# A change to a kernel

A Trainium2 kernel in raw Bass. Each change is traced through the code before it is run; then its result is given, and at the end why.

## The inputs

From the reference program:

~~~python
kernel_name = 'mk_gnn_ffn_d1_gnn_r8_03ea4a'
~~~

The reference program's inputs, by name, type and shape:

~~~text
x: float32 [1250, 1024]
src: int32 [20000]
dst: int32 [20000]
L0_gnn_W: float32 [1024, 1024]
L0_gnn_b: float32 [1024]
L0_ffn_router_w: float32 [8, 1024]
L0_ffn_router_b: float32 [8]
L0_ffn_w1: float32 [8, 512, 1024]
L0_ffn_b1: float32 [8, 512]
L0_ffn_w2: float32 [8, 1024, 512]
L0_ffn_b2: float32 [8, 1024]
L0_ffn_ln_w: float32 [1024]
L0_ffn_ln_b: float32 [1024]
~~~

## The kernel

This version passes the check below. Parts that the changes do not touch are left out, as marked.

~~~python
from contextlib import ExitStack
import concourse.bass as bass
from concourse import mybir
from concourse.alu_op_type import AluOpType as ALU
F32 = mybir.dt.float32
F16 = mybir.dt.float16
F8 = mybir.dt.float8e4
I32 = mybir.dt.int32
U32 = mybir.dt.uint32
ACT = mybir.ActivationFunctionType
AXX = mybir.AxisListType.X
ds = bass.ds
P = 128
N = 1250
NT = -(-N // P)
NP = NT * P
D = 1024
DK = D // P
HALF = 512
E = 20000
EP = P
ET = -(-E // EP)
BIG = 1000.0
NE = 8
FF = 512
FK = FF // P
PIECES = 8
STAGES = 4
NW = 4 * NT
# ... lines 30 to 36 left out
SPLIT = 4096
# ... lines 38 to 44 left out
NORM_GROUPS = (0,), (1,), (2,), (3, 4, 5), (6, 7, 8, 9)
QUARTERS = 4
AGAIN = 4
WSCALE = 256.0
EPS1 = 1e-5
EPS2 = 1e-12
CT = 3
CH = CT * P
CPE = -(-N // CH)
CAP = CPE * CH
NROW = NP + CH
MAXC = NE + 2 * N // CH + 2
# ... lines 57 to 62 left out
BASE = 336
# ... lines 64 to 67 left out
FIRST = 0, 1
FIRST_CH = len(FIRST) * P
FIRST_TILES = 7
PLAN = 32
EARLY = 4
# ... lines 73 to 77 left out
class Steps:
    def __init__(self, eng, sem):
        self.eng, self.sem, self.base, self.k = eng, sem, 0, 0
    def enter(self, base):
        self.base, self.k = base, 0
    def did(self, ins):
        self.k += 1
        ins.then_inc(self.sem, 1)
    def wait(self):
        self.eng.wait_ge(self.sem, self.base + self.k)
    def link(self, ins):
        self.did(ins)
        self.wait()
def build(nc, x, src, dst, dst_rows, wst, b, router_w, router_b, b1, b2, ln_w, ln_b,
          x2_rows, cw_rows, acc_rows, slot_table, out):
    ctx = ExitStack()
    with ctx:
        def sb(name, shape, dt):
            return ctx.enter_context(nc.sbuf_tensor(name, shape, dt))
        def sem(name):
            return ctx.enter_context(nc.semaphore(name))
# ... lines 99 to 113 left out
        ident16 = sb("ident16", [P, P], F16)
        ones16 = sb("ones16", [P, P], F16)
# ... lines 116 to 121 stand in the diff
        edges_i = sb("edges_i", [EP, 2 * ET], I32)
        src_i = edges_i[:, 0:ET]
        dst_i = edges_i[:, ET:]
        slot_no16 = edges_i[:, 0:CH // 2].bitcast(F16)
# ... lines 126 to 171 left out
        xn = work[:, 0:D]
        x2t = work[:, D:2 * D].bitcast(F16)
        xs = work[:, 2 * D:3 * D].bitcast(F16)
# ... lines 175 to 182 left out
        mv = sb("mv", [P, 2], F32)
        std = sb("std", [P, 2], F32)
        rstd = sb("rstd", [P, 1], F32)
# ... lines 186 to 190 left out
        lasts_i = sb("lasts_i", [1, 4], I32)
        hold = sb("hold", [P, 2], F32)
# ... lines 193 to 204 left out
        oh_all = sb("oh_all", [P, NT * 2 * NE], F32)
# ... lines 206 to 216 left out
        cnt = sb("cnt", [1, NE], F32)
        scan = sb("scan", [1, 4, 2 * NE], F32)
# ... lines 219 to 221 left out
        last_chunk = sb("last_chunk", [1, 1], I32)
# ... lines 223 to 226 left out
        plans_f = sb("plans_f", [1, NE], F32)
        plans = sb("plans", [1, NE], I32)
        chunk_i = sb("chunk_i", [1, MAXC], F32)
        chunk_skip = ranges[:].bitcast(F32).rearrange("o (c e) -> o c e", e=NE)
        chunk_f = sb("chunk_f", [1, MAXC], F32)
        chunk_ups = chunk_i[:].bitcast(I32)
        chunk_downs = chunk_f[:].bitcast(I32)
        chunk_at = sb("chunk_at", [1, MAXC], I32)
        gap_e = sb("gap_e", [P, NT], F32)
        wt = edges_i[:, CH // 2:CH // 2 + 2 * NT].bitcast(F32)
        cw = sb("cw", [P, NT * NE], F32)
        cw2 = sb("cw2", [P, NT * NE], F32)
        b1t = sb("b1t", [P, NE * FK], F32)
# ... lines 240 to 242 left out
        ids_known = edges_i[:, CH // 2 + 2 * NT:CH // 2 + 2 * NT + CT]
        ids_sum = edges_i[:, CH // 2 + 2 * NT + CT:CH // 2 + 2 * NT + 2 * CT].bitcast(F32)
# ... lines 245 to 250 left out
        y32 = counts[:, at:at + FK * CH]
        at += FK * CH
        y_hi = counts[:, at:at + FK * CH // 2].bitcast(F16)
        at += FK * CH // 2
        y_lo = counts[:, at:at + FK * CH // 2].bitcast(F16)
# ... lines 256 to 265 left out
        e_hi = [w[:, 0:PIECES * D] for w in (wbuf0, wbuf1)]
        e_lo = [w[:, PIECES * D:2 * PIECES * D] for w in (wbuf0, wbuf1)]
# ... lines 268 to 277 left out
        ps = ctx.enter_context(nc.psum_tensor("ps", [P, 8 * HALF], F32))
        def bank(i, n=1):
            return ps[:, i * HALF:(i + n) * HALF]
# ... lines 281 to 288 left out
        agg_ps = [bank(0, 2), bank(2, 2)]
        x2t_ps = [bank(4 + h)[:].bitcast(F16) for h in range(2)]
        router_ps = bank(6)
# ... lines 292 to 299 stand in the diff
        down_ps = [bank(6), bank(7)]
        act_step5 = sem("act_step5")
# ... lines 302 to 307 left out
        chunks_done = sem("chunks_done")
        consts_done = sem("consts_done")
# ... lines 310 to 315 stand in the diff
        lo_read = sem("lo_read")
        lo_turned = sem("lo_turned")
# ... lines 318 to 320 left out
        cw_done = sem("cw_done")
# ... lines 322 to 328 left out
        down_read = sem("down_read")
        dst_rows_in = sem("dst_rows_in")
        dve_step = sem("dve_step")
        dve_step3 = sem("dve_step3")
# ... lines 333 to 338 left out
        first_turned = sem("first_turned")
        first_up_done = sem("first_up_done")
        first_gelu_done = sem("first_gelu_done")
        first_ids_done = sem("first_ids_done")
        third_id_done = sem("third_id_done")
        slot_hot_done = sem("slot_hot_done")
        slot_hot_used = sem("slot_hot_used")
        gap_done = sem("gap_done")
        gap_exp = sem("gap_exp")
        gelu_done = sem("gelu_done")
# ... lines 349 to 362 left out
        plans_done = sem("plans_done")
# ... lines 364 to 369 left out
        router_done = sem("router_done")
# ... lines 371 to 390 left out
        var_done = sem("var_done")
# ... lines 392 to 398 left out
        x2_first_stored = sem("x2_first_stored")
        x2_stored = sem("x2_stored")
        x2t_done = sem("x2t_done")
        x2t_hi_done = sem("x2t_hi_done")
        x2t_lo_done = sem("x2t_lo_done")
# ... lines 404 to 407 left out
        xn_done = sem("xn_done")
        xrest_in = sem("xrest_in")
        xs_done = sem("xs_done")
        xs_hi_done = sem("xs_hi_done")
# ... lines 412 to 415 left out
        y_lo_done = sem("y_lo_done")
# ... lines 417 to 421 left out
        y_lo_first = sem("y_lo_first")
# ... lines 423 to 432 left out
        def stored(eng, r):
            eng.wait_ge(x2_first_stored, 16 * min(r, FIRST_TILES))
            eng.wait_ge(x2_stored, 16 * r + 16 * max(r - FIRST_TILES, 0))
# ... lines 436 to 439 left out
        def extra_steps(eng, w):
            first = eng.value_load(ranges[0:1, w:w + 1], min_val=0, max_val=ET - 1)
            steps = eng.value_load(ranges[0:1, NW + w:NW + w + 1], min_val=0, max_val=SPLIT ** 2 - 1)
# ... lines 443 to 445 left out
        def _(pool):
# ... lines 447 to 474 left out
            g.iota(slot_ids[:], [[0, NE * CPE], [1, CT]], base=0, channel_multiplier=CT).then_inc(table_in, 1)
            g.memset(zero_row, 0.0).then_inc(spare_in, 1)
            def columns(m):
                for w in range(4 * m, 4 * m + 4):
                    first = pool.value_load(ranges[0:1, w:w + 1], min_val=0, max_val=ET - 1)
# ... lines 480 to 483 left out
            g.tensor_tensor(bias_lo[0:1, :], bias_row, bias2[0:1, :], ALU.subtract).then_inc(bias_lo_done, 1)
# ... lines 485 to 489 left out
            def split_lo(q, hi, lo):
                s = q % STAGES
                cs = slice(q % PIECES * D, (q % PIECES + 1) * D)
                pool.wait_ge(w_hi_done, q + 1)
                g.tensor_tensor(lo[:, cs], stage[:, s * D:(s + 1) * D], hi[:, cs], ALU.subtract).then_inc(w_lo_done, 1)
            def xs_lo(m):
                pool.wait_ge(xs_hi_done, m + 1)
                g.tensor_tensor(xs[:, D:], xn, xs[:, 0:D], ALU.subtract).then_inc(xs_done, 1)
            def gather_first(i, ids, tiles):
                g.indirect_dma_start(out=gx0[i], out_offset=None, in_=x2_rows[0:CH + tiles * P, :],
                                     in_offset=bass.IndirectOffsetOnAxis(ap=ids[:, i:i + 1].bitcast(U32), axis=0)
                                     ).then_inc(gathered[i] if i in FIRST else third_in, 16)
# ... lines 502 to 528 stand in the diff
                    g.indirect_dma_start(out=cw_next[:, i * NE:(i + 1) * NE], out_offset=None, in_=cw_rows,
                                         in_offset=bass.IndirectOffsetOnAxis(ap=ids[:, i:i + 1].bitcast(U32), axis=0)
# ... lines 531 to 536 left out
            def chunk_ids(c, into):
                no = pool.value_load(chunk_at[0:1, ds(c, 1)], min_val=0, max_val=NE * CPE - 1)
                st4.did(g.tensor_copy(into[:], slot_ids[:, ds(no * CT, CT)]))
                st4.wait()
                settle(pool)
            pool.wait_ge(table_loaded, 16)
            pool.wait_ge(chunks_done, 1)
# ... lines 544 to 551 left out
            def chunk(c, ahead=None, last=False):
# ... lines 553 to 556 left out
                else:
# ... lines 558 to 560 left out
                    pool.sem_inc(rows_added, 1)
# ... lines 562 to 698 left out
        def _(act):
# ... lines 700 to 811 left out
            def hs_hi(m):
                a.activation(hs[:, ds(m * 2 * D, D)], t[:, ds(m * D, D)], ACT.Copy,
                             scale=dis[:, ds(m, 1)]).then_inc(hs_hi_done, 1)
# ... lines 815 to 821 left out
            a.activation(rw_hi[:], rw[:], ACT.Copy, scale=WSCALE).then_inc(rw_hi_done, 1)
            def turn_copied(p):
                act.wait_ge(first_done, p + 1)
                a.activation(x4[:, p * 4 * CH:(p + 1) * 4 * CH].rearrange("p (b c) -> p b c", c=CH)[:, :, 0:FIRST_CH],
                             first_ps[p % 2].rearrange("p (b c) -> p b c", c=FIRST_CH), ACT.Copy).then_inc(first_turned, 1)
# ... lines 827 to 831 left out
            def x2t_hi(r):
                act.wait_ge(x2t_done, r + 1)
                act.wait_ge(router_done, r)
                a.activation(x2t[:, 0:D], x2t_ps[0], ACT.Copy).then_inc(x2t_hi_done, 1)
            for r in range(NT):
                if r >= 1:
# ... lines 838 to 855 stand in the diff
            act.dma_start(b2_row[0], b2[0:1, :].rearrange("o d -> (o d)").partition_broadcast(P)).then_inc(b2_in[0], 16)
            act.sem_inc(gelu_done, FK)
            act.sem_inc(x4_turned, DK + 2)
            def turned(c, j):
                act.wait_ge(x4_done, c * DK + (j + 1))
                a.activation(x4[:, j * 2 * CH:(j + 1) * 2 * CH], x4_ps[j % 2], ACT.Copy).then_inc(x4_turned, 1)
            def piece_hi(e, j, split):
                s = j % STAGES
                act.wait_ge(stage_in[s], (e + 2) * (16 * PIECES // STAGES) + 16 * (j // STAGES + 1))
                a.activation(split[:, j * D:(j + 1) * D], stage[:, s * D:(s + 1) * D], ACT.Copy,
# ... lines 866 to 875 stand in the diff
            for q in range(2):
                third_copied(q)
            def chunk(c, e, split, first=False, last=False):
                if split is not None and not first:
                    for j in range(EARLY):
                        piece_hi(e, j, split)
                for f in range(FK):
                    act.wait_ge(up_done, c * FK + (f + 1))
                    settle(act)
                    if first:
                        a.activation(y32[:, f * CH + FIRST_CH:(f + 1) * CH], third_up_ps[f], ACT.Gelu, bias=b1t[:, f:f + 1],
                                     scale=1.0 / WSCALE).then_inc(gelu_done, 1)
                        continue
                    a.activation(y32[:, f * CH:(f + 1) * CH], up_ps[f], ACT.Gelu, bias=b1t[:, ds(e * FK + f, 1)],
                                 scale=1.0 / WSCALE).then_inc(gelu_done, 1)
                if last:
# ... lines 892 to 899 stand in the diff
                              ).then_inc(b2_in[1 - h], 16)
            def expert(e, h, split):
                plan = act.value_load(plans[0:1, ds(e, 1)], min_val=0, max_val=PLAN ** 2 * 4 - 1)
                c0, c1 = plan // (4 * PLAN), plan // 4 % PLAN
# ... lines 904 to 922 left out
            act.wait_ge(plans_done, 1)
# ... lines 924 to 955 left out
        def _(dve):
# ... lines 957 to 1179 left out
            def hs_lo(m):
                dve.wait_ge(hs_hi_done, m + 1)
                v.scalar_tensor_tensor(hs[:, ds(m * 2 * D + D, D)], t[:, ds(m * D, D)], dis[:, ds(m, 1)],
                                       hs[:, ds(m * 2 * D, D)], ALU.mult, ALU.subtract).then_inc(hs_lo_done, 1)
# ... lines 1184 to 1189 left out
            v.scalar_tensor_tensor(rw_lo[:], rw[:], WSCALE, rw_hi[:], ALU.mult, ALU.subtract).then_inc(rw_lo_done, 1)
            st3.link(v.tensor_scalar(first_slot[:], first_slot[:], float(P), None, ALU.mult))
            st3.link(v.tensor_copy(carry[:], first_slot[:]))
            def x2t_lo(r):
                dve.wait_ge(x2t_done, r + 1)
                dve.wait_ge(router_done, r)
                v.tensor_copy(x2t[:, D:], x2t_ps[1]).then_inc(x2t_lo_done, 1)
            def add_agg(r):
# ... lines 1198 to 1200 left out
                for n in range(2):
                    cs = slice(r * D + n * HALF, r * D + (n + 1) * HALF)
                    dve.wait_ge(agg_done, 2 * r + n + 1)
# ... lines 1204 to 1228 stand in the diff
                st3.link(v.max(top[:], logits[:]))
                st3.did(v.tensor_scalar(gap[:, r:r + 1], top[:, 1:2], top[:, 0:1], None, ALU.subtract))
                st3.link(v.max_index(top_i[:], top[:], logits[:]))
                st3.link(v.tensor_copy(top_f[:], top_i[:, 0:2]))
                for n in range(2):
                    ins = v.tensor_scalar(choice(r)[:, n * NE:(n + 1) * NE], expert_no[:], top_f[:, n:n + 1], None,
                                          ALU.is_equal)
                    ins.then_inc(mask_done, 1)
            def number_slots(r):
                dve.wait_ge(rank_done, r + 1)
                st3.did(v.tensor_tensor(chosen[:], choice(r)[:, 0:1], choice(r)[:, NE:NE + 1], ALU.add))
                st3.link(v.tensor_tensor(slot_of[:], rank_ps[:, 0:NE], carry[:], ALU.add))
                if r >= 2:
                    dve.wait_ge(slot_hot_used, r - 1)
                first = 0 if r < FIRST_TILES else FIRST_CH
                v.tensor_scalar(slot_hot[r % 2][:, first:], slot_no16[:, first:], slot_of[:, 0:1], chosen[:],
                                ALU.is_equal, ALU.mult).then_inc(slot_hot_done, 1)
            def place_slots(r):
                st3.link(v.tensor_tensor(slot_pick[:].rearrange("p (n e) -> p n e", n=2),
# ... lines 1248 to 1257 stand in the diff
                v.scalar_tensor_tensor(slots[:, 2 * r:2 * r + 2], slot_i[:], -float(P * CPT - 1), slot_m[:],
                                       ALU.mult, ALU.add).then_inc(slots_done, 1)
# ... lines 1260 to 1263 left out
                else:
                    st3.link(v.tensor_tensor(carry[:], rank_ps[:, NE:2 * NE], carry[:], ALU.add))
                    if r == FIRST_TILES - 1:
                        st3.link(v.tensor_scalar(carry[:, 0:1], carry[:, 0:1], float(FIRST_CH), None, ALU.max))
                    st3.did(v.tensor_scalar(last_ends[:, r:r + 1], carry[0:1, NE - 1:NE], -float((NE - 1) * CAP * P), None,
                                            ALU.add))
# ... lines 1270 to 1334 stand in the diff
                dve.wait_ge(cw_in, c * (16 * CT) + 16 * CT)
                v.tensor_copy(cw_chunk[:], cw_next[:]).then_inc(cw_copied, 1)
# ... lines 1337 to 1339 left out
            def piece_lo(e, j, split):
                hi, lo = split
                s = j % STAGES
# ... lines 1343 to 1360 stand in the diff
                v.scalar_tensor_tensor(o, down_ps[k % 2], 1.0 / WSCALE, b2_row[h][:, k % 2 * HALF:(k % 2 + 1) * HALF],
                                       ALU.mult, ALU.add).then_inc(down_read, 1)
            def weigh_rows(c, k, e):
                o = y_out[k // 2][:, k % 2 * HALF:(k % 2 + 1) * HALF]
                dve.wait_ge(down_read, c * (2 * CT) + (k + 3))
                ins = v.tensor_scalar(o, o, cw_chunk[:, ds(k // 2 * NE + e, 1)], None, ALU.mult)
                if k % 2:
                    ins.then_inc(y_ready, 1)
            def rows_out(c, e):
# ... lines 1370 to 1396 stand in the diff
                    piece_lo(0, EARLY + k - 4, split)
                rows_out(0, 0)
# ... lines 1399 to 1412 stand in the diff
                for k in range(2 * CT):
                    evict(c, k, h)
# ... lines 1415 to 1425 left out
            LINKS4 = FK
            def expert(e, h, pair, split):
# ... lines 1428 to 1437 left out
                else:
                    chunk(c0, e, h, split)
# ... lines 1440 to 1446 stand in the diff
            st3.link(v.tensor_scalar(needs_f[:], last_ends[:], 0.0, 1.0, ALU.is_gt, ALU.add))
            for i in range(1, CT):
                st3.link(v.scalar_tensor_tensor(needs_f[:], last_ends[:], float(i * P), needs_f[:], ALU.is_gt, ALU.add))
# ... lines 1450 to 1464 left out
            for n, tiles in enumerate(LAST_GROUPS):
# ... lines 1466 to 1473 left out
                st5.wait()
                for r in own:
                    st5.did(v.bn_aggr(mv5[:, r, :], stats5[:, r, :]))
                st5.wait()
# ... lines 1478 to 1501 left out
        def _(pe):
# ... lines 1503 to 1686 left out
            def turn2(r):
                pe.wait_ge(xs_done, NT + r + 1)
                pe.wait_ge(x2t_hi_done, r)
                pe.wait_ge(x2t_lo_done, r)
                for h in range(2):
                    for j in range(DK):
                        ins = nc.tensor.transpose(x2t_ps[h][:, j * P:(j + 1) * P], xs[:, h * D + j * P:h * D + (j + 1) * P],
                                                  ident16[:])
                ins.then_inc(x2t_done, 1)
            def route(r):
                pe.wait_ge(x2t_hi_done, r + 1)
                pe.wait_ge(x2t_lo_done, r + 1)
                pe.wait_ge(mask_done, 2 * r)
                if r == 0:
                    pe.wait_ge(rw_lo_done, 1)
                o = router_ps[:, 0:NE]
                for k in range(DK):
                    hi, lo, ws = slice(k * P, (k + 1) * P), slice(D + k * P, D + (k + 1) * P), slice(k * NE, (k + 1) * NE)
                    mm(o, x2t[:, hi], rw_hi[:, ws], start=(k == 0), stop=False)
                    mm(o, x2t[:, hi], rw_lo[:, ws], start=False, stop=False)
                    ins = mm(o, x2t[:, lo], rw_hi[:, ws], start=False, stop=(k == DK - 1))
                ins.then_inc(router_done, 1)
            def rank(r):
                pe.wait_ge(mask_done, 2 * r + 2)
                pe.wait_ge(slots_done, r)
                first, second = choice(r)[:, 0:NE], choice(r)[:, NE:2 * NE]
# ... lines 1713 to 1721 left out
            def number(r):
                pe.wait_ge(slot_hot_done, r + 1)
                for i in range(CT) if r < FIRST_TILES else range(len(FIRST), CT):
                    ins = mm(ids_ps[:, i, r:r + 1], slot_hot[r % 2][:, i * P:(i + 1) * P], token16[:, r:r + 1],
                             start=True, stop=True)
                ins.then_inc(slot_hot_used, 1)
            def turn_first(p):
# ... lines 1729 to 1735 stand in the diff
                    for h in range(2):
                        for i in FIRST:
                            at = (j % 2 * 2 + h) * FIRST_CH + i * P
                            ins = nc.tensor.transpose(first_ps[p % 2][:, at:at + P],
                                                      gx0[i].bitcast(F16)[:, h * D + j * P:h * D + (j + 1) * P], ident16[:])
                ins.then_inc(first_done, 1)
            def first_products(j, f):
                ws = slice(j * FF + f * P, j * FF + (f + 1) * P)
                x_hi, x_lo = [x4[:, at:at + FIRST_CH] for at in (2 * j * CH, (2 * j + 1) * CH)]
                o = first_up_ps[f]
                mm(o, e_hi[0][:, ws], x_hi, start=(j == 0 and f % 2 == 0), stop=False, skip_group_check=True)
                mm(o, e_hi[0][:, ws], x_lo, start=False, stop=False, skip_group_check=True)
                return mm(o, e_lo[0][:, ws], x_hi, start=False, stop=(j == DK - 1), skip_group_check=True)
            def up_first(j):
# ... lines 1750 to 1759 stand in the diff
                        for h in range(2):
                            at = (j % (DK // 2) * 2 + h) * P
# ... lines 1762 to 1764 left out
            def up_third():
                for js in [(j,) for j in range(DK - 3)] + [(DK - 3, DK - 2, DK - 1)]:
                    pe.wait_ge(third_turned, js[-1] // (DK // 2) + 1)
                    for f in range(FK):
# ... lines 1769 to 1775 left out
                        if js[-1] == DK - 1:
                            ins.then_inc(up_done, 1)
            pe.wait_ge(count_hi_read, NG * COUNTS_BY_PE)
# ... lines 1779 to 1820 stand in the diff
                pe.wait_ge(x4_turned, c * DK + (j + 1))
                for i in range(CT):
                    if j == 0:
                        pe.wait_ge(gathered[i], c * 16 + (16 if i in FIRST else 0))
                    for h in range(2):
                        at = c % 2 * (2 * CT * D) + ((2 * i + h) * D + j * P)
                        ins = nc.tensor.transpose(x4_ps[j % 2][:, h * CH + i * P:h * CH + (i + 1) * P], rows16[:, ds(at, P)],
                                                  ident16[:])
                ins.then_inc(x4_done, 1)
            def up(c, w, wide=CH):
                for js in [(j,) for j in range(DK - 2)] + [(DK - 2, DK - 1)]:
                    for j in js:
                        pe.wait_ge(x4_turned, c * DK + (j + 3))
# ... lines 1834 to 1843 left out
            def down_part(c, w, k):
                i, n = k // 2, k % 2
                pe.wait_ge(down_read, c * (2 * CT) + (k + 1))
                for f in range(FK):
                    if isinstance(c, int) and c == 0:
                        if k == 0:
                            pe.wait_ge(y_lo_first, f + 1)
                        elif k == 2 * len(FIRST):
                            pe.wait_ge(y_lo_done, f + 1)
# ... lines 1853 to 1883 left out
            def first_chunk():
                down_part(0, 0, 0)
                down_part(0, 0, 1)
                pe.wait_ge(third_in, 16)
# ... lines 1888 to 1903 stand in the diff
                w = e % 2 * WB
                pe.wait_ge(gelu_done, c * FK + 2 * FK)
# ... lines 1906 to 1965 left out
~~~

## The check

Each version is built for the chip and then run in the instruction-level simulator with its race detector on. The run must end, and the outputs must be finite and agree with the reference within bounds. A version can fail by a data race, a semaphore race, a deadlock, NaN or inf, wrong values, a read of memory that it has not written, or a refusal by the build. The simulator fills memory that was never written with NaN and refuses most reads of bytes that still belong to an earlier tile. The race detector takes semaphore waits and drains, with what follows from them, as order. Queue order serves between TensorE's matmuls and transposes, except in the row-tile case below; on another engine it does not order a compute instruction's write after an earlier compute instruction's read, whatever the distance. It also counts as data races, when nothing orders them, two engines on one PSUM bank and 32-partition quadrant, reads included; two matmuls from different row tiles of one tiling mode into one bank and quadrant; and two Pool instructions in which different Q7 cores both read or both write the same 16 partitions, the cores being counted from each operand's start partition. A wait on an engine's compute instruction covers its earlier compute instructions. Most reads of SBUF or PSUM bytes last written under another tensor's name are refused, padding included.

## Change 1, to the kernel above

~~~diff
--- before.py
+++ after.py
@@ -116,6 +116,7 @@
         zeros16 = sb("zeros16", [P, P], F16)
         token16 = sb("token16", [P, NT], F16)
         chosen = sb("chosen", [P, 1], F32)
+        shift_last = sb("shift_last", [P, 1], F32)
         tri16 = sb("tri16", [P, P], F16)
         tile_no = sb("tile_no", [P, 2], F32)
         b_row = sb("b_row", [P, D], F32)
@@ -292,8 +293,8 @@
         rank_ps = bank(7)
         ids_ps = bank(6)[:, 64:64 + CT * NT].rearrange("p (i r) -> p i r", i=CT)
         up_ps = [ps[:, c * HALF:c * HALF + CH] for c in range(FK)]
-        first_up_ps = [ps[:, f * FIRST_CH:(f + 1) * FIRST_CH] for f in range(FK)]
-        first_ps = [bank(i)[:].bitcast(F16) for i in (2, 3)]
+        first_up_ps = [ps[:, 2 * HALF + f * FIRST_CH:2 * HALF + (f + 1) * FIRST_CH] for f in range(FK)]
+        first_ps = [bank(i)[:].bitcast(F16) for i in (0, 1)]
         third_ps = [bank(i)[:].bitcast(F16) for i in (4, 5)]
         third_up_ps = [bank(f)[:, 0:CH - FIRST_CH] for f in range(FK)]
         x4_ps = [ps[:, (4 + i) * HALF:(4 + i) * HALF + CH].bitcast(F16) for i in range(2)]
@@ -310,6 +311,7 @@
         consts_in = sem("consts_in")
         count_done = sem("count_done")
         shift_done = sem("shift_done")
+        shift_last_done = sem("shift_last_done")
         count_hi_read = sem("count_hi_read")
         cols_done = sem("cols_done")
         ct_in = [sem(f"ct_in{i}") for i in range(2)]
@@ -502,27 +504,27 @@
             pool.wait_ge(lnb_in, 16)
             pool.wait_ge(consts_in, 16 * 5)
             for r in range(NT + 2):
-                if r < NT - 1:
+                if r <= FIRST_TILES:
                     xs_lo(NT + r)
-                if r < PIECES:
-                    split_lo(PIECES + r, e_hi[0], e_lo[0])
+                if r == FIRST_TILES + 1:
+                    pool.wait_ge(x2_first_stored, 16 * FIRST_TILES)
+                    pool.wait_ge(first_ids_done, 1)
+                    for i in FIRST:
+                        gather_first(i, ids_known, FIRST_TILES)
+                if r == NT + 1:
+                    pool.wait_ge(x2_stored, 16 * NT + 16 * (NT - FIRST_TILES))
+                    pool.wait_ge(third_id_done, 1)
+                    for i in range(len(FIRST), CT):
+                        gather_first(i, ids_known, NT)
                 if 2 <= r:
-                    if r - 1 == FIRST_TILES:
-                        pool.wait_ge(x2_first_stored, 16 * FIRST_TILES)
-                        pool.wait_ge(first_ids_done, 1)
-                        for i in FIRST:
-                            gather_first(i, ids_known, FIRST_TILES)
-                    if r == NT + 1:
-                        pool.wait_ge(x2_stored, 16 * NT + 16 * (NT - FIRST_TILES))
-                        pool.wait_ge(third_id_done, 1)
-                        for i in range(len(FIRST), CT):
-                            gather_first(i, ids_known, NT)
                     pool.wait_ge(slots_done, r - 1)
                     for n in range(2):
                         c = 2 * (r - 2) + n
                         g.indirect_dma_start(out=slot_table, out_offset=bass.IndirectOffsetOnAxis(
                             ap=slots[:, c:c + 1].bitcast(U32), axis=0), in_=token_no[:, r - 2:r - 1],
                             in_offset=None).then_inc(scattered_first if r - 2 < FIRST_TILES else scattered, 16)
+                if r < PIECES:
+                    split_lo(PIECES + r, e_hi[0], e_lo[0])
             st4 = Steps(pool, pool_step4)
             def gather_weights(ids):
                 for i in range(CT):
@@ -838,18 +840,28 @@
                     x2t_hi(r - 1)
                 sqrt_var(r)
                 if r == NT - 1:
-                    a.activation(x2t[:, D:], x2t_ps[1], ACT.Copy).then_inc(x2t_lo_done, 1)
-                act.wait_ge(xn_done, NT + r + 1)
+                    turn_copied(0)
+                    act.wait_ge(shift_last_done, 1)
+                else:
+                    act.wait_ge(xn_done, NT + r + 1)
                 act.wait_ge(x2t_done, r)
                 stored(act, r)
-                a.activation(xs[:, 0:D], xn, ACT.Copy).then_inc(xs_hi_done, 1)
+                if r == NT - 1:
+                    a.activation(xs[:, 0:D], t[:, r * D:(r + 1) * D], ACT.Identity, bias=shift_last[:],
+                                 scale=rstd[:]).then_inc(xs_hi_done, 1)
+                else:
+                    a.activation(xs[:, 0:D], xn, ACT.Copy).then_inc(xs_hi_done, 1)
                 if r < PIECES:
                     split_hi(PIECES + r, e_hi[0])
-            turn_copied(0)
             turn_copied(1)
             x2t_hi(NT - 1)
             turn_copied(2)
             turn_copied(3)
+            a.activation(hold[:, 1:2], hold[:, 0:1], ACT.Gelu)
+            for f in range(FK):
+                act.wait_ge(first_up_done, f + 1)
+                a.activation(y32[:, f * CH:f * CH + FIRST_CH], first_up_ps[f], ACT.Gelu, bias=b1t[:, f:f + 1],
+                             scale=1.0 / WSCALE).then_inc(first_gelu_done, 1)
             act.wait_ge(gap_done, 1)
             a.activation(gap_e[:], gap[:], ACT.Exp).then_inc(gap_exp, 1)
             a.activation(hold[:, 1:2], hold[:, 0:1], ACT.Gelu)
@@ -866,10 +878,6 @@
                              scale=WSCALE).then_inc(w_hi_done, 1)
             for j in range(EARLY):
                 piece_hi(0, j, e_hi[1])
-            act.wait_ge(first_up_done, 1)
-            for f in range(FK):
-                a.activation(y32[:, f * CH:f * CH + FIRST_CH], first_up_ps[f], ACT.Gelu, bias=b1t[:, f:f + 1],
-                             scale=1.0 / WSCALE).then_inc(first_gelu_done, 1)
             act.wait_ge(ranges2_done, 1)
             more_first = act.value_load(ranges2[0:1, 3, 0:1], min_val=0, max_val=1)
             end_first = act.value_load(ranges2[0:1, 1, 0:1], min_val=1, max_val=MAXC - 2)
@@ -892,8 +900,8 @@
                     return
                 for j in range(DK):
                     turned(c + 1, j)
-                    if split is not None and 2 <= j < 2 + PIECES - EARLY:
-                        piece_hi(e, EARLY + j - 2, split)
+                    if split is not None and (j % 2 and j // 2 < PIECES - EARLY if first else 2 <= j < 2 + PIECES - EARLY):
+                        piece_hi(e, EARLY + (j // 2 if first else j - 2), split)
             def next_bias(e, h, c0):
                 act.wait_ge(y_ready_b2, c0 + 1)
                 act.dma_start(b2_row[1 - h], b2[ds(e + 1, 1), :].rearrange("o d -> (o d)").partition_broadcast(P)
@@ -1204,25 +1212,36 @@
                     st3.did(v.scalar_tensor_tensor(t[:, cs], agg_ps[r % 2][:, n * HALF:(n + 1) * HALF], dis[:, r:r + 1],
                                                    t[:, cs], ALU.mult, ALU.add))
                     if r == NT - 1 and n == 0:
-                        place(r - 2)
+                        place_slots(FIRST_TILES - 1)
+                        xs_lo_of(r - 1)
+                        choose(r - 2)
+                if r == FIRST_TILES + 1:
+                    number_slots(FIRST_TILES - 1)
                 st3.wait()
                 layernorm_stats((t[:, r * D:r * D + HALF], t[:, r * D + HALF:(r + 1) * D]), EPS1, st3
                                 ).then_inc(var_done, 1)
-                if 1 <= r < NT - 1:
+                if r >= 1:
                     x2t_lo(r - 1)
                 if r == FIRST_TILES + 1:
-                    place(FIRST_TILES - 1)
+                    dve.wait_ge(slot_hot_used, FIRST_TILES)
+                    st3.link(v.tensor_reduce(ids_sum[:, 0:len(FIRST)], ids_ps[:, 0:len(FIRST), 0:FIRST_TILES], AXX, ALU.add))
+                    v.tensor_copy(ids_known[:, 0:len(FIRST)], ids_sum[:, 0:len(FIRST)]).then_inc(first_ids_done, 1)
                 dve.wait_ge(std_done, len(NORM_GROUPS) + r + 1)
                 st3.link(v.reciprocal(rstd[:], std[:, 1:2]))
                 st3.link(newton_col(rstd[:], std[:, 0:1], q_col[:], st3))
+                if r == NT - 1:
+                    v.scalar_tensor_tensor(shift_last[:], mv[:, 0:1], -1.0, rstd[:], ALU.mult, ALU.mult
+                                           ).then_inc(shift_last_done, 1)
                 dve.wait_ge(xs_done, NT + r)
                 stored(dve, r)
                 v.tensor_scalar(xn, t[:, r * D:(r + 1) * D], mv[:, 0:1], rstd[:], ALU.subtract,
                                 ALU.mult).then_inc(xn_done, 1)
                 if r == NT - 1:
-                    choose(r - 1)
-                    dve.wait_ge(xs_hi_done, NT + r + 1)
-                    v.tensor_tensor(xs[:, D:], xn, xs[:, 0:D], ALU.subtract).then_inc(xs_done, 1)
+                    xs_lo_of(r)
+            def xs_lo_of(r):
+                dve.wait_ge(xn_done, NT + r + 1)
+                dve.wait_ge(xs_hi_done, NT + r + 1)
+                v.tensor_tensor(xs[:, D:], xn, xs[:, 0:D], ALU.subtract).then_inc(xs_done, 1)
             def choose(r):
                 dve.wait_ge(router_done, r + 1)
                 st3.link(v.scalar_tensor_tensor(logits[:], router_ps[:, 0:NE], 1.0 / WSCALE, rb_row[:], ALU.mult, ALU.add))
@@ -1248,10 +1267,6 @@
                                          choice(r).rearrange("p (n e) -> p n e", n=2),
                                          slot_of[:].unsqueeze(1).to_broadcast([P, 2, NE]), ALU.mult))
                 st3.link(v.tensor_reduce(slot_f[:], slot_pick[:].rearrange("p (n e) -> p n e", n=2), AXX, ALU.add))
-                if r == NT - 1:
-                    dve.wait_ge(slot_hot_used, NT)
-                    st3.link(v.tensor_reduce(ids_sum[:, len(FIRST):], ids_ps[:, len(FIRST):, :], AXX, ALU.add))
-                    v.tensor_copy(ids_known[:, len(FIRST):], ids_sum[:, len(FIRST):]).then_inc(third_id_done, 1)
                 st3.did(v.tensor_scalar(slot_m[:], slot_f[:], float(CPT), None, ALU.mult))
                 st3.link(v.tensor_copy(slot_i[:], slot_f[:]))
                 st3.link(v.tensor_scalar(slot_i[:], slot_i[:], 7, None, ALU.logical_shift_right))
@@ -1270,65 +1285,38 @@
             def place(r):
                 number_slots(r)
                 place_slots(r)
-            for r in range(NT + 2):
-                if r == FIRST_TILES + 2:
-                    dve.wait_ge(slot_hot_used, FIRST_TILES)
-                    st3.link(v.tensor_reduce(ids_sum[:, 0:len(FIRST)], ids_ps[:, 0:len(FIRST), 0:FIRST_TILES], AXX, ALU.add))
-                    v.tensor_copy(ids_known[:, 0:len(FIRST)], ids_sum[:, 0:len(FIRST)]).then_inc(first_ids_done, 1)
-                if 2 <= r and r != NT:
+            def halves_of(fs, steps):
+                steps.link(v.tensor_copy(y_hi[:, fs], y32[:, fs]))
+                return v.tensor_tensor(y_lo[:, fs], y32[:, fs], y_hi[:, fs], ALU.subtract)
+            def first_halves(f):
+                dve.wait_ge(first_gelu_done, f + 1)
+                halves_of(slice(f * CH, f * CH + FIRST_CH), st3).then_inc(y_lo_first, 1)
+            def third_id():
+                dve.wait_ge(slot_hot_used, NT)
+                st3.link(v.tensor_reduce(ids_sum[:, len(FIRST):], ids_ps[:, len(FIRST):, :], AXX, ALU.add))
+                v.tensor_copy(ids_known[:, len(FIRST):], ids_sum[:, len(FIRST):]).then_inc(third_id_done, 1)
+            for r in range(NT):
+                if 2 <= r < NT - 1:
                     choose(r - 2)
-                if r < NT:
-                    add_agg(r)
-                if r == NT:
-                    number_slots(r - 2)
-                    x2t_lo(r - 1)
-                    place_slots(r - 2)
-                if r == NT + 1:
-                    st3.wait()
-                    v.engine_nop().then_inc(gap_done, 1)
-                if 2 <= r and r - 2 not in (FIRST_TILES - 1, NT - 3, NT - 2):
+                add_agg(r)
+                if 2 <= r <= FIRST_TILES:
                     place(r - 2)
-            dve.wait_ge(gap_exp, 1)
-            st3.link(v.tensor_scalar(wt[:, NT:], gap_e[:], 1.0, None, ALU.add))
-            st3.link(v.reciprocal(wt[:, 0:NT], wt[:, NT:]))
-            st3.link(v.tensor_tensor(wt[:, NT:], gap_e[:], wt[:, 0:NT], ALU.mult))
-            oh_v = oh_all[:].bitcast(F16)[:, 0:NT * 2 * NE].rearrange("p (r n e) -> p n r e", n=2, e=NE)
-            for n, d in ((0, cw), (1, cw2)):
-                st3.did(v.tensor_tensor(d[:].rearrange("p (r e) -> p r e", e=NE), oh_v[:, n],
-                                        wt[:, n * NT:(n + 1) * NT].unsqueeze(2).to_broadcast([P, NT, NE]), ALU.mult))
+            place(NT - 3)
+            x2t_lo(NT - 1)
+            choose(NT - 2)
+            place(NT - 2)
+            choose(NT - 1)
             st3.wait()
-            v.tensor_tensor(cw[:], cw[:], cw2[:], ALU.add).then_inc(cw_done, 1)
-            st3.did(v.memset(scan[:], 0.0))
-            st3.link(v.tensor_scalar(ranges2_f[:, 0, :], cnt[:], float(CH), 1.0, ALU.is_gt, ALU.add))
-            for k in range(2, CPE):
-                st3.link(v.scalar_tensor_tensor(ranges2_f[:, 0, :], cnt[:], float(k * CH), ranges2_f[:, 0, :],
-                                                ALU.is_gt, ALU.add))
-            st3.link(v.tensor_copy(scan[:, 0, NE:], ranges2_f[:, 0, :]))
-            for k in range(3):
-                st3.link(v.tensor_tensor(scan[:, k + 1, NE:], scan[:, k, NE:], scan[:, k, NE - 2 ** k:2 * NE - 2 ** k],
-                                         ALU.add))
-            st3.did(v.tensor_copy(ranges2_f[:, 1, :], scan[:, 3, NE:]))
-            st3.did(v.tensor_scalar(ranges2_f[:, 3, :], ranges2_f[:, 0, :], 1.0, 1.0, ALU.subtract, ALU.min))
-            st3.did(v.tensor_scalar(ranges2_f[:, 2, :], ranges2_f[:, 0, :], -1.0, float(CPE), ALU.mult, ALU.add))
-            st3.link(v.tensor_tensor(scan[:, 0, 0:NE], scan[:, 3, NE:], ranges2_f[:, 0, :], ALU.subtract))
-            st3.link(v.tensor_copy(ranges2_f[:, 0, :], scan[:, 0, 0:NE]))
-            v.tensor_copy(ranges2[:], ranges2_f[:]).then_inc(ranges2_done, 1)
-            for k, ap in enumerate((last_chunk[:], lasts_i[0:1, 1:2], lasts_i[0:1, 2:3])):
-                st3.did(v.tensor_scalar(ap, ranges2_f[:, 1, NE - 1:NE], -(k + 1.0), None, ALU.add))
-            st3.wait()
-            over_e = [1, MAXC, NE]
-            st3.link(v.tensor_tensor(chunk_skip, chunk_i[:].unsqueeze(2).to_broadcast(over_e),
-                                     ranges2_f[:, 1, :].unsqueeze(1).to_broadcast(over_e), ALU.is_ge))
-            st3.link(v.tensor_tensor(chunk_skip, chunk_skip,
-                                     ranges2_f[:, 2, :].unsqueeze(1).to_broadcast(over_e), ALU.mult))
-            st3.link(v.tensor_reduce(chunk_f[:], chunk_skip, AXX, ALU.add))
-            st3.link(v.tensor_tensor(chunk_f[:], chunk_f[:], chunk_i[:], ALU.add))
-            v.tensor_scalar(chunk_at[:], chunk_f[:], float(NE * CPE - 1), None, ALU.min).then_inc(chunks_done, 1)
-            dve.wait_ge(ranges2_done, 1)
-            more_first = dve.value_load(ranges2[0:1, 3, 0:1], min_val=0, max_val=1)
-            end_first = dve.value_load(ranges2[0:1, 1, 0:1], min_val=1, max_val=MAXC - 2)
+            v.engine_nop().then_inc(gap_done, 1)
+            first_halves(0)
+            number_slots(NT - 1)
+            first_halves(1)
+            third_id()
+            first_halves(2)
+            place_slots(NT - 1)
+            first_halves(3)
+            dve.sem_inc(down_read, 2)
             st4 = Steps(dve, dve_step4)
-            dve.sem_inc(down_read, 2)
             dve.sem_inc(y_ready_b2, 1)
             dve.sem_inc(rows_added, 1)
             def weights_of(c):
@@ -1343,18 +1331,6 @@
                 dve.wait_ge(w_hi_done, e * PIECES + (2 * PIECES + j + 1))
                 v.scalar_tensor_tensor(lo[:, j * D:(j + 1) * D], stage[:, s * D:(s + 1) * D], WSCALE,
                                        hi[:, j * D:(j + 1) * D], ALU.mult, ALU.subtract).then_inc(e_lo_done, 1)
-            st3.link(v.tensor_scalar(plans_f[:], ranges2_f[:, 0, :], float(PLAN), None, ALU.mult))
-            st3.link(v.tensor_tensor(plans_f[:], plans_f[:], ranges2_f[:, 1, :], ALU.add))
-            st3.link(v.tensor_scalar(plans_f[:], plans_f[:], 4.0, None, ALU.mult))
-            st3.link(v.scalar_tensor_tensor(plans_f[:], cnt[:], float(BASE), plans_f[:], ALU.is_gt, ALU.add))
-            st3.link(v.tensor_scalar(chunk_downs, chunk_at[:], CPE.bit_length() - 1, None, ALU.logical_shift_right))
-            st3.link(v.tensor_scalar(chunk_ups, chunk_downs, float(PIECES), -float(FK), ALU.mult, ALU.add))
-            st3.did(v.tensor_scalar(chunk_ups, chunk_ups, float(FK), None, ALU.max))
-            st3.link(v.tensor_scalar(chunk_downs, chunk_downs, float(PIECES), float(FK), ALU.mult, ALU.max))
-            v.tensor_copy(plans[:], plans_f[:]).then_inc(plans_done, 1)
-            def halves_of(fs):
-                st4.link(v.tensor_copy(y_hi[:, fs], y32[:, fs]))
-                return v.tensor_tensor(y_lo[:, fs], y32[:, fs], y_hi[:, fs], ALU.subtract)
             def evict(c, k, h):
                 o = y_out[k // 2][:, k % 2 * HALF:(k % 2 + 1) * HALF]
                 dve.wait_ge(down_done, c * (2 * CT) + (k + 2))
@@ -1370,27 +1346,28 @@
                 dve.wait_ge(y_ready, c * CT + CT)
                 v.tensor_copy(hold[:, 1:2], hold[:, 0:1]).then_inc(y_ready_b2, 1)
             def first_chunk(split):
-                st4.enter(0)
-                for j in range(2):
-                    piece_lo(0, j, split)
-                for f in range(FK):
-                    dve.wait_ge(first_gelu_done, f + 1)
-                    halves_of(slice(f * CH, f * CH + FIRST_CH)).then_inc(y_lo_first, 1)
-                stored(dve, NT)
                 dve.wait_ge(lnb_in, 16)
                 dve.wait_ge(b2_in[0], 16)
-                for k in range(3):
-                    evict(0, k, 0)
-                    if 2 + k < EARLY:
-                        piece_lo(0, 2 + k, split)
-                for f in range(FK):
-                    dve.wait_ge(gelu_done, FK + f + 1)
-                    halves_of(slice(f * CH + FIRST_CH, (f + 1) * CH)).then_inc(y_lo_done, 1)
+                stored(dve, NT)
+                evict(0, 0, 0)
+                weights_of_all()
+                evict(0, 1, 0)
+                chunks_of_all()
+                evict(0, 2, 0)
+                piece_lo(0, 0, split)
+                plans_of_all()
+                piece_lo(0, 1, split)
                 evict(0, 3, 0)
                 weights_of(0)
                 dve.wait_ge(cw_copied, 1)
+                piece_lo(0, 2, split)
                 for k in range(4):
                     weigh_rows(0, k, 0)
+                st4.enter(0)
+                for f in range(FK):
+                    dve.wait_ge(gelu_done, FK + f + 1)
+                    halves_of(slice(f * CH + FIRST_CH, (f + 1) * CH), st4).then_inc(y_lo_done, 1)
+                piece_lo(0, 3, split)
                 for k in range(4, 2 * CT):
                     evict(0, k, 0)
                     weigh_rows(0, k, 0)
@@ -1399,14 +1376,44 @@
                 for j in range(EARLY + 2, PIECES):
                     piece_lo(0, j, split)
                 add_lnb(0)
+            def weights_of_all():
+                dve.wait_ge(gap_exp, 1)
+                st3.link(v.tensor_scalar(wt[:, NT:], gap_e[:], 1.0, None, ALU.add))
+                st3.link(v.reciprocal(wt[:, 0:NT], wt[:, NT:]))
+                st3.link(v.tensor_tensor(wt[:, NT:], gap_e[:], wt[:, 0:NT], ALU.mult))
+                oh_v = oh_all[:].bitcast(F16)[:, 0:NT * 2 * NE].rearrange("p (r n e) -> p n r e", n=2, e=NE)
+                for n, d in ((0, cw), (1, cw2)):
+                    st3.did(v.tensor_tensor(d[:].rearrange("p (r e) -> p r e", e=NE), oh_v[:, n],
+                                            wt[:, n * NT:(n + 1) * NT].unsqueeze(2).to_broadcast([P, NT, NE]), ALU.mult))
+                st3.wait()
+                v.tensor_tensor(cw[:], cw[:], cw2[:], ALU.add).then_inc(cw_done, 1)
+            def chunks_of_all():
+                over_e = [1, MAXC, NE]
+                st3.link(v.tensor_tensor(chunk_skip, chunk_i[:].unsqueeze(2).to_broadcast(over_e),
+                                         ranges2_f[:, 1, :].unsqueeze(1).to_broadcast(over_e), ALU.is_ge))
+                st3.link(v.tensor_tensor(chunk_skip, chunk_skip,
+                                         ranges2_f[:, 2, :].unsqueeze(1).to_broadcast(over_e), ALU.mult))
+                st3.link(v.tensor_reduce(chunk_f[:], chunk_skip, AXX, ALU.add))
+                st3.link(v.tensor_tensor(chunk_f[:], chunk_f[:], chunk_i[:], ALU.add))
+                v.tensor_scalar(chunk_at[:], chunk_f[:], float(NE * CPE - 1), None, ALU.min).then_inc(chunks_done, 1)
+            def plans_of_all():
+                st3.link(v.tensor_scalar(plans_f[:], ranges2_f[:, 0, :], float(PLAN), None, ALU.mult))
+                st3.link(v.tensor_tensor(plans_f[:], plans_f[:], ranges2_f[:, 1, :], ALU.add))
+                st3.link(v.tensor_scalar(plans_f[:], plans_f[:], 4.0, None, ALU.mult))
+                st3.link(v.scalar_tensor_tensor(plans_f[:], cnt[:], float(BASE), plans_f[:], ALU.is_gt, ALU.add))
+                st3.link(v.tensor_scalar(chunk_downs, chunk_at[:], CPE.bit_length() - 1, None, ALU.logical_shift_right))
+                st3.link(v.tensor_scalar(chunk_ups, chunk_downs, float(PIECES), -float(FK), ALU.mult, ALU.add))
+                st3.did(v.tensor_scalar(chunk_ups, chunk_ups, float(FK), None, ALU.max))
+                st3.link(v.tensor_scalar(chunk_downs, chunk_downs, float(PIECES), float(FK), ALU.mult, ALU.max))
+                v.tensor_copy(plans[:], plans_f[:]).then_inc(plans_done, 1)
             def chunk(c, e, h, split, last=False):
-                st4.enter(FK + c * LINKS4)
+                st4.enter(c * LINKS4)
                 if split is not None:
                     for j in range(EARLY):
                         piece_lo(e, j, split)
                 for f in range(FK):
                     dve.wait_ge(gelu_done, c * FK + (FK + f + 1))
-                    halves_of(slice(f * CH, (f + 1) * CH)).then_inc(y_lo_done, 1)
+                    halves_of(slice(f * CH, (f + 1) * CH), st4).then_inc(y_lo_done, 1)
                 weights_of(c)
                 dve.wait_ge(cw_copied, c + 1)
                 dve.wait_ge(rows_added, c + 1)
@@ -1440,7 +1447,28 @@
                     with dve.If(c1 > c0 + 1):
                         with dve.Fori(c0 + 1, c1) as c:
                             chunk(c, e, h, None)
+            st3.did(v.memset(scan[:], 0.0))
+            st3.link(v.tensor_scalar(ranges2_f[:, 0, :], cnt[:], float(CH), 1.0, ALU.is_gt, ALU.add))
+            for k in range(2, CPE):
+                st3.link(v.scalar_tensor_tensor(ranges2_f[:, 0, :], cnt[:], float(k * CH), ranges2_f[:, 0, :],
+                                                ALU.is_gt, ALU.add))
+            st3.link(v.tensor_copy(scan[:, 0, NE:], ranges2_f[:, 0, :]))
+            for k in range(3):
+                st3.link(v.tensor_tensor(scan[:, k + 1, NE:], scan[:, k, NE:], scan[:, k, NE - 2 ** k:2 * NE - 2 ** k],
+                                         ALU.add))
+            st3.did(v.tensor_copy(ranges2_f[:, 1, :], scan[:, 3, NE:]))
+            st3.did(v.tensor_scalar(ranges2_f[:, 3, :], ranges2_f[:, 0, :], 1.0, 1.0, ALU.subtract, ALU.min))
+            st3.did(v.tensor_scalar(ranges2_f[:, 2, :], ranges2_f[:, 0, :], -1.0, float(CPE), ALU.mult, ALU.add))
+            st3.link(v.tensor_tensor(scan[:, 0, 0:NE], scan[:, 3, NE:], ranges2_f[:, 0, :], ALU.subtract))
+            st3.link(v.tensor_copy(ranges2_f[:, 0, :], scan[:, 0, 0:NE]))
+            v.tensor_copy(ranges2[:], ranges2_f[:]).then_inc(ranges2_done, 1)
+            for k, ap in enumerate((last_chunk[:], lasts_i[0:1, 1:2], lasts_i[0:1, 2:3])):
+                st3.did(v.tensor_scalar(ap, ranges2_f[:, 1, NE - 1:NE], -(k + 1.0), None, ALU.add))
+            st3.wait()
             first_chunk((e_hi[1], e_lo[1]))
+            dve.wait_ge(ranges2_done, 1)
+            more_first = dve.value_load(ranges2[0:1, 3, 0:1], min_val=0, max_val=1)
+            end_first = dve.value_load(ranges2[0:1, 1, 0:1], min_val=1, max_val=MAXC - 2)
             st3.link(v.tensor_tensor(last_base[:], ranges2_f[:, 1, NE - 1:NE], ranges2_f[:, 0, NE - 1:NE], ALU.subtract))
             st3.link(v.tensor_scalar(last_base[:], last_base[:], float(CH), -float(CH), ALU.mult, ALU.add))
             st3.link(v.tensor_scalar(last_ends[:], last_ends[:], last_base[:, 0:1], None, ALU.subtract))
@@ -1729,7 +1757,7 @@
                 if p >= 2:
                     pe.wait_ge(first_turned, p - 1)
                 elif p == 0:
-                    pe.wait_ge(var_done, len(NORM_GROUPS) + NT)
+                    pe.wait_ge(var_done, len(NORM_GROUPS) + NT - 1)
                     for i in FIRST:
                         pe.wait_ge(gathered[i], 16)
                 for j in (2 * p, 2 * p + 1):
@@ -1750,10 +1778,14 @@
                 pe.wait_ge(first_turned, j // 2 + 1)
                 if j == 0:
                     pe.wait_ge(w_lo_done, 2 * PIECES)
+                    pe.wait_ge(var_done, len(NORM_GROUPS) + NT)
                 for f in range(FK):
+                    first_products(j, f)
+            def up_first_last(f):
+                pe.wait_ge(first_turned, DK // 2)
+                for j in range(DK // 2, DK):
                     ins = first_products(j, f)
-                if j == DK - 1:
-                    ins.then_inc(first_up_done, 1)
+                ins.then_inc(first_up_done, 1)
             def turn_third():
                 for q in range(2):
                     for j in range(q * DK // 2, (q + 1) * DK // 2):
@@ -1779,42 +1811,44 @@
             for i in range(2):
                 pe.wait_ge(ct_in[i], 16 * (NT - COUNTS_BY_PE) // 2)
             for r in range(NT):
-                aggregate(r, 0)
-                if r >= 4:
-                    number(r - 4)
-                if r == FIRST_TILES + 2:
+                if r == NT - 1:
+                    aggregate(r, 0, range(4))
                     number(FIRST_TILES - 1)
+                    aggregate(r, 0, range(4, NT))
                     pe.wait_ge(first_ids_done, 1)
+                else:
+                    aggregate(r, 0)
+                    if r >= 4:
+                        number(r - 4)
                 if r >= 2:
                     route(r - 2)
-                if r == NT - 1:
-                    aggregate(r, 1, range(NT - 3))
-                    rank(r - 2)
-                    aggregate(r, 1, range(NT - 3, NT))
-                    turn2(r - 1)
-                    continue
                 aggregate(r, 1)
                 if r >= 1:
                     turn2(r - 1)
                 if r >= 2:
                     rank(r - 2)
-            number(NT - 3)
-            route(NT - 2)
+                if r == NT - 2:
+                    number(FIRST_TILES - 2)
             turn_first(0)
             turn_first(1)
+            route(NT - 2)
+            up_first(0)
+            up_first(1)
+            turn2(NT - 1)
+            turn_first(2)
+            up_first(2)
+            number(NT - 3)
+            route(NT - 1)
+            turn_first(3)
+            up_first(3)
             rank(NT - 2)
-            turn2(NT - 1)
-            up_first(0)
+            up_first_last(0)
             number(NT - 2)
-            route(NT - 1)
-            turn_first(2)
-            up_first(1)
+            up_first_last(1)
             rank(NT - 1)
-            up_first(2)
-            turn_first(3)
+            up_first_last(2)
             number(NT - 1)
-            for j in range(3, DK):
-                up_first(j)
+            up_first_last(3)
             pe.sem_inc(down_done, 1)
             pe.sem_inc(x4_done, DK)
             def turn4(c, j):
@@ -1888,16 +1922,18 @@
                 turn_third()
                 down_part(0, 0, 2)
                 up_third()
+                turn4(1, 0)
+                turn4(1, 1)
                 down_part(0, 0, 3)
                 pe.wait_ge(chunks_done, 1)
                 pe.wait_ge(plans_done, 1)
                 following = entry_of(1)
-                turn4(1, 0)
-                turn4(1, 1)
                 for k in range(4, 2 * CT):
+                    turn4(1, 2 * k - 6)
+                    turn4(1, 2 * k - 5)
                     down_part(0, 0, k)
-                    for j in range(3 * k - 10, 3 * k - 7):
-                        turn4(1, j)
+                turn4(1, 6)
+                turn4(1, 7)
                 return following
             def up_next(c, entry):
                 e, plan, need = entry
~~~

### Trace

1. Hunks in order.
- New `shift_last` [P,1] F32, semaphore `shift_last_done`.
- `first_up_ps` moves from banks 0-1 to columns 1024..2047; `first_ps` moves from banks 2-3 to 0-1.
- Pool: `xs_lo` for r 0..7, first gathers at r=8, `split_lo` last in each trip.
- ACT: `turn_copied(0)` inside trip 9, last `xs` high half by Identity, first-chunk Gelus earlier and one by one.
- ACT `turned`/`piece_hi` interleave changes for the first chunk.
- DVE `add_agg`: tile 6 split up, first ids at r=8, `shift_last`, `xs_lo_of`.
- DVE `place_slots` and loop tail: `third_id`, `first_halves`, new order of `choose`/`place`.
- DVE `first_chunk` with weights, chunks and plans split out; `chunk` enters `c * LINKS4`; the scan is moved.
- PE: `turn_first(0)` waits one tile less, `up_first` is split into j 0..3 and `up_first_last(f)`, new order of `number`/`route`/`rank`, `turn4` spread.

2. Is `shift_last` written before it is read? DVE writes it with `.then_inc(shift_last_done, 1)` after the linked `newton_col`; ACT does `act.wait_ge(shift_last_done, 1)` first. The operand is a [P,1] F32 SBUF bias, legal for ACT. ACT computes t·rstd − mean·rstd, the same value as `xn` up to rounding, and `xs[:, D:]` takes the residue against `xn`. Closed.

3. Does the count of `xs_done` still reach 2·NT? Pool gives tiles 0..7 (`r <= FIRST_TILES`); DVE gives tile 8 by `xs_lo_of(r - 1)` and tile 9 by `xs_lo_of(r)`. PE `turn2(8)` wants 19 and `turn2(9)` wants 20. `xs_lo_of(8)` runs after agg_done 19 for tile 9, and waits xs_hi_done 19, raised by ACT trip 8. The totals match.

4. Does tile 6 deadlock? DVE trip 8: `choose(6)`, then in `add_agg(8)` `number_slots(6)` waits rank_done 7 and slot_hot_used 5. PE trip 8 issues `number(4)`, `route(6)`, `aggregate`, `turn2(7)`, `rank(6)`, `number(5)`; rank(6) wants slots_done 6, given by `place(5)` in DVE trip 7. DVE then waits slot_hot_used 7. PE trip 9 runs `aggregate(r, 0, range(4))` and `number(6)`, which wants slot_hot_done 7, already given. `pe.wait_ge(first_ids_done, 1)` follows and DVE supplies it. `route(7)` wants mask_done 14: met. `rank(7)` wants slots_done 7, from `place_slots(6)` between the halves of tile 9. No cycle.

5. Does ACT trip 9 stop? `turn_copied(0)` wants first_done 1. `turn_first(0)` needs var_done len(NORM_GROUPS)+9 (tile 8) and the gathers; Pool issues them at r=8 after first_ids_done 1. PE has issued all of trip 9 by then, and trip 9 needs x2t_hi_done 8 and xs_done 19, both independent of this copy. `up_first(1)` waits first_turned 1, then `turn2(9)` waits xs_done 20, which needs ACT's scaled copy after `turn_copied(0)`. It moves. The full aliasing of `x4` lies in omitted lines.

6. Banks 0-3: tile 8 uses `agg_ps[0]` (banks 0,1), tile 9 `agg_ps[1]` (banks 2,3). `turn_first(0)` writes bank 0 after var_done for tile 8, which follows DVE's reads. `up_first(0)` adds `pe.wait_ge(var_done, len(NORM_GROUPS) + NT)`, after tile 9's reads. The bank swap itself is guarded.

7. What about neighbours within banks 2 and 3? FIRST_CH = 256. f=0 holds columns 1024..1279, f=1 holds 1280..1535: both bank 2. f=2 and f=3 hold 1536..2047: bank 3. ACT now does `act.wait_ge(first_up_done, f + 1)` and reads `first_up_ps[f]`. For f=0 it starts at value 1, raised by the last matmul of `up_first_last(0)`. PE goes on: `number(NT - 2)` waits slot_hot_done 9, then `up_first_last(1)` waits only `first_turned` 4 and writes columns 1280..1535 of bank 2 on all four quadrants.

8. Does anything hold `up_first_last(1)` behind ACT's first Gelu? A route would have to pass through first_gelu_done. DVE waits for it in `first_halves(0)`, after `place(NT - 2)`, `choose(NT - 1)` and the `gap_done` nop. slot_hot_done 9 comes from `number_slots(8)`, earlier on DVE. first_turned 4 comes from `turn_copied(3)`, earlier on ACT than the Gelus. So the read of f=0 and the write of f=1 are unordered. The removed code had one increment after j=7 for every f, hence no PE write in those banks beside the reads. The Trainium skill's PSUM page says that two engines on one bank and quadrant collide even at disjoint columns. That is a failure of the bank rule. The f=2 / f=3 pair is different in part: `number(NT - 1)` stands between and waits slot_hot_done 10, which DVE issues after `first_halves(0)`, so only the Gelu of f=0 is covered, not f=2.

9. Bank 6 holds `router_ps` and `ids_ps`. PE tail: `route(8)`, ..., `number(7)`, `route(9)`. DVE tail: `place(7)`, `x2t_lo(9)`, `choose(8)`. `choose(8)` reads `router_ps` once router_done is 9. `number(7)` writes `ids_ps` after slot_hot_done 8, raised inside `place(7)`, ahead of `choose(8)`. Nothing makes `number(7)` wait for mask_done 18; only `route(9)` (mask_done 2·9) and `rank(8)` do, both after it. The read and the write are unordered: a second bank race. Before the change, `number(NT - 3)` preceded `route(NT - 2)`, so that read could not yet exist. `number(8)` against the read in `choose(9)` is likewise free: `rank(8)` waits only for mask_done 18.

10. Remaining counts: `dve.sem_inc(down_read, 2)` still precedes the first `evict`; the six added `turn4` pairs run j=0,1, then 2,3 and 4,5 for k=4,5, then 6,7, eight in all, against ACT's eight `turned`. Step base: `first_chunk` enters 0 with FK links left on st4, and `LINKS4 = FK` with `c * LINKS4` gives FK at c=1, consistent. `piece_hi` for the first chunk at odd j: j=1,3,5,7 gives pieces 4..7, four pieces.

11. Weighing: no deadlock or wrong count emerges on the printed lines, and the build has no visible objection. The unordered bank accesses in steps 8 and 9 depend on no data, and a detector that judges by semaphore order should report them on any schedule. Bank 6 is met first, bank 2 shortly after. The forecast is a data race on a PSUM bank.

Verdict before the run: it fails with a data race (chance of passing: 4 in 100).

### Result

The version failed with a data race.

~~~text
PsumBankConflict: PSUM bank conflict (core 0): DVE READ(ps) and the earlier PE WRITE(ps) both use PSUM bank 6, partitions 0-31, and nothing orders them: the earlier instruction is PE instruction #1881 and engine DVE is only synchronized with PE instructions through #1860.
Prior Instruction I-14753 :  PE Matmult wait:S[slot_hot_done]>=8 out=[dt.float32@ps_set+3163:[[4096, 128], [1, 1]]] in=[dt.float16@token16_set+7:[[10, 128], [1, 1]], dt.float16@slot_hot_set+256:[[384, 128], [1, 128]]] start_tensor_calc=True stop_tensor_calc=True tile_size=(128, 128) tile_position=(0, 0)  update:S[slot_hot_used]++1
Current Instruction I-8314 : DVE TensorScalarPtr wait:S[router_done]>=9 out=[dt.float32@logits_set:[[8, 128], [1, 8]]] in=[dt.float32@ps_set+3072:[[4096, 128], [1, 8]], 0.00390625, dt.float32@rb_row_set:[[8, 128], [1, 8]]] op0=AluOpType.mult reverse0=False op1=AluOpType.add reverse1=False apply_transpose=False is_tensor_scalar_addr=False is_scalar_tensor_tensor=True is_tensor_tensor_scan=False negate_second_output=False  update:S[dve_step3]++1
~~~

## Trying a fix

Step 9 found it: `number(NT - 3)`, PE #1881, waits only slot_hot_done 8 while `choose(NT - 2)` reads bank 6 after router_done 9 (PE #1860). `number(NT - 2)` repeats the slip; step 8's bank 2 and 3 Gelus need the same bank-wide order.

~~~diff
--- before.py
+++ after.py
@@ -860,5 +860,5 @@
             a.activation(hold[:, 1:2], hold[:, 0:1], ACT.Gelu)
             for f in range(FK):
-                act.wait_ge(first_up_done, f + 1)
+                act.wait_ge(first_up_done, f // 2 * 2 + 2)
                 a.activation(y32[:, f * CH:f * CH + FIRST_CH], first_up_ps[f], ACT.Gelu, bias=b1t[:, f:f + 1],
                              scale=1.0 / WSCALE).then_inc(first_gelu_done, 1)
@@ -1838,4 +1838,5 @@
             turn_first(2)
             up_first(2)
+            pe.wait_ge(mask_done, 2 * (NT - 1))
             number(NT - 3)
             route(NT - 1)
@@ -1844,4 +1845,5 @@
             rank(NT - 2)
             up_first_last(0)
+            pe.wait_ge(mask_done, 2 * NT)
             number(NT - 2)
             up_first_last(1)
~~~

mask_done 18 and 20 follow the reads in `choose(8)` and `choose(9)`, whose routes precede the waits on PE, so no cycle arises. The Gelus now start at first_up_done 2 and 4, once their bank is finished; `number(9)` needs only Gelu 0, reachable from value 2. Counts stay unchanged. The main risk is another hazard in left-out lines, through buffer aliases or the reordered tail, which the first race hid. Chance of passing: 77 in 100.

The patched version passed the check.

The run confirms that the three waits pass together; none was tested alone, and the patched version was not run on a chip. It cures the fault with real order.

"router_done 9 (PE #1860)" is false: `x2t_lo(NT - 1)` waits for x2t_done 10, and 8 transposes, 12 products and `number(7)` make the 21 up to #1881.

Given up: Gelus 0 and 2 beside the other half's products, and `up_first_last(1)` beside `choose(9)`, since `number(8)` ahead of it now waits for mask_done 20.

## Why change 1 failed

The bank decides, not the columns: the Trainium skill's PSUM page says that two engines on one bank and quadrant conflict even at disjoint columns. It measures `PSUM_COLLISION`, status 1004 and wrong reader data on trn2 when accesses overlap, so a chip is at risk.

Before the change, `number(NT - 3)` and `number(NT - 2)` each stood ahead of the route whose `router_done` the read awaits.

The trace in hindsight. Step 9 decided it. Its further pair, `number(8)` against `choose(9)`, also stands in the code, but no run shows it; the patched version orders it by `mask_done` 20.

One false step, 10: "the six added turn4 pairs". There are four pairs, (0,1), (2,3), (4,5), (6,7), hence its eight calls.

Step 8's race in bank 2, and its f=2/f=3 twin in bank 3, follow from the code but no run shows them. The patched version has neither: each Gelu waits until both products of its bank are finished.

Step 5 left the `x4` aliasing to left-out lines. The stop at bank 6 settled nothing about steps after it; the patched version's pass shows no further fault behind it.

To carry over. When matmul groups are reordered on PE, list every tensor sharing a PSUM bank and 32-partition quadrant, and for each moved write check that every access of another engine there, at any column, is ordered either before the write or after it. A wait for the write's own input does not cover a read that the other engine issues later.
